# A change to a kernel

A Trainium2 kernel in raw Bass. Each change is traced through the code before it is run; then its result is given, and at the end why.

## The inputs

From the reference program:

~~~python
kernel_name = 'mk_decoder_postln_d2_seqx_r4_bc47c2'
~~~

The reference program's inputs, by name, type and shape:

~~~text
x: float32 [8, 100, 256]
ctx_1024: float32 [8, 361, 256]
mask_Bx1xSxS2_ik1: int32 [8, 1, 100, 361]
L0_attn_Wa_w: float32 [64, 256]
L0_attn_Wa_b: float32 [64]
L0_attn_B_w: float32 [64, 256]
L0_attn_C_w: float32 [256, 64]
L0_attn_D_w: float32 [256, 256]
L0_xattn_Wq: float32 [256, 256]
L0_xattn_bq: float32 [256]
L0_xattn_Wk: float32 [256, 256]
L0_xattn_bk: float32 [256]
L0_xattn_Wv: float32 [256, 256]
L0_xattn_bv: float32 [256]
L0_xattn_Wo: float32 [256, 256]
L0_xattn_bo: float32 [256]
L0_ffn_gate_w: float32 [8, 256]
L0_ffn_expert_w: float32 [8, 256, 256]
L0_ffn_expert_b: float32 [8, 256]
L0_ffn_combine_w: float32 [256, 256]
L1_attn_norm_w: float32 [4, 256]
L1_attn_W_in: float32 [4, 1024, 256]
L1_attn_conv_w: float32 [4, 512, 4]
L1_attn_conv_b: float32 [4, 512]
L1_attn_W_x: float32 [4, 96, 512]
L1_attn_W_dt: float32 [4, 512, 64]
L1_attn_b_dt: float32 [4, 512]
L1_attn_A_log: float32 [4, 512, 16]
L1_attn_D: float32 [4, 512]
L1_attn_W_out: float32 [4, 256, 512]
L1_xattn_Wq: float32 [256, 256]
L1_xattn_bq: float32 [256]
L1_xattn_Wk: float32 [256, 256]
L1_xattn_bk: float32 [256]
L1_xattn_Wv: float32 [256, 256]
L1_xattn_bv: float32 [256]
L1_xattn_Wo: float32 [256, 256]
L1_xattn_bo: float32 [256]
L1_ffn_clip_x: float32 [1]
L1_ffn_clip_down: float32 [1]
L1_ffn_w_gate: float32 [704, 256]
L1_ffn_w_up: float32 [704, 256]
L1_ffn_w_down: float32 [256, 704]
~~~

## The kernel

This version passes the check below. Parts that the changes do not touch are left out, as marked.

~~~python
from contextlib import ExitStack
import concourse.bass as bass
from concourse import mybir
ALU = mybir.AluOpType
ACT = mybir.ActivationFunctionType
F32 = mybir.dt.float32
BF16 = mybir.dt.bfloat16
I32 = mybir.dt.int32
AX = mybir.AxisListType
RMAX = bass.bass_isa.ReduceOp.max
B, S, D = 8, 100, 256
SK = 361
T = B * S
P = 128
KD = D // P
NST = 64
# ... lines 17 to 19 left out
E, TOP = 8, 2
# ... lines 21 to 26 left out
GT = GB * S
I = 704
# ... lines 29 to 36 left out
SET_EXP_TANH = 0
# ... lines 38 to 50 left out
SLOWEST = 1e-27
AT = {
    "K": (0, 1),
    "K1": (6, 7),
    "V0": (2, 3, 4),
# ... lines 56 to 61 stand in the diff
    "N1": 6,
    "N1e": 8,
    "XT": 9,
    "LG": 10,
    "G": 11,
    "E": (10, 11, 12, 13),
# ... lines 68 to 142 left out
        self.eng, self.sem, self.n = eng, sem, 0
# ... lines 144 to 148 left out
class Region:
    def __init__(self, tensor, at=0):
        self.t, self.at = tensor, at
    def take(self, *shape, dtype=F32):
        n = 1
        for s in shape:
            n *= s
        words = n if dtype != BF16 else (n + 1) // 2
        a = self.t[:, self.at:self.at + words]
        self.at += words
        if dtype != F32:
            a = a.bitcast(dtype)
        if len(shape) == 2:
            a = a.rearrange("p (a b) -> p a b", a=shape[0])
        elif len(shape) == 3:
            a = a.rearrange("p (a b c) -> p a b c", a=shape[0], b=shape[1])
        elif len(shape) == 4:
            a = a.rearrange("p (a b c d) -> p a b c d", a=shape[0], b=shape[1], c=shape[2])
        return a
class AttnRows:
# ... lines 169 to 180 left out
    def take_queries(self, region):
        self.x1 = region.take(2, D)
        self.x2T = region.take(2, KD * S)
        self.mk = region.take(2, SK, dtype=I32)
        self.mb = region.take(2, SK + 1, dtype=BF16)
        self.vm = region.take(2, SK)
def decoder(nc, inp, out):
    ctx = ExitStack()
    with ctx:
        def sem(name):
            return ctx.enter_context(nc.semaphore(name))
        def sb(name, shape, dt=F32):
            return ctx.enter_context(nc.sbuf_tensor(name, shape, dt))
        ps = ctx.enter_context(nc.psum_tensor("ps", [P, 8, 512], F32))
        psf = ps[:, :, :].rearrange("p k n -> p (k n)")
        x_tok = sb("x_tok", [S, B, D])
        xm = sb("xm", [S, B, D])
        ident = sb("ident", [P, P])
        identb = sb("identb", [P, P], BF16)
        cst = sb("cst", [P, 4])
        ones_row = sb("ones_row", [1, P])
        wq, wk, wv = (sb(n, [P, KD, D]) for n in ("wq", "wk", "wv"))
        wo = sb("wo", [P, 4, D])
        bq, bk = sb("bq", [P, KD]), sb("bk", [P, KD])
        bvb, bob = sb("bvb", [P, D]), sb("bob", [S, D])
        head8, head_rows = sb("head8", [P, H // KD]), sb("head_rows", [P, 2])
        stat = sb("stat", [P, 4, 24])
        WORDS = 45400
        arena = sb("arena", [P, WORDS])
        front = Region(arena)
        front_rows = AttnRows()
        front_rows.take_inputs(front)
        front_rows.take_scores(front)
        front_rows.take_results(front)
        front_rows.take_queries(front)
        qT_in = front.take(KD, T)
        xT0 = front.take(KD, T)
        hst = front.take(T)
        dec = front.take(T)
        wa, wb = front.take(KD, NST), front.take(KD, NST)
        cw_, dw_ = front.take(D), front.take(KD, D)
# ... lines 222 to 228 stand in the diff
        so = front.take(2, 2 * D)
        mx = front.take(2, D)
        mxT = front.take(2, KD * S)
        ltri = front.take(E, E)
        cmp1, cmp2, probs = front.take(E, E), front.take(E, E), front.take(2, E)
        spread = front.take(P)
# ... lines 235 to 242 left out
        assert front.at <= mam.at
# ... lines 244 to 248 left out
        tail = Region(arena, max(mam.at, front.at))
# ... lines 250 to 271 left out
        wg_q, wu_q = ffn.take(IC, D, dtype=BF16), ffn.take(IC, D, dtype=BF16)
        wd_q = ffn.take(KD, I, dtype=BF16)
        wgT, wuT = ffn.take(KD, I, dtype=BF16), ffn.take(KD, I, dtype=BF16)
        wdT = ffn.take(IC, D, dtype=BF16)
        xT5 = ffn.take(KD, T)
        xqT = ffn.take(KD, T, dtype=BF16)
# ... lines 278 to 280 left out
        hh = ffn.take(IC, T)
        hq = ffn.take(IC, T, dtype=BF16)
        sil = ffn.take(2, GT)
        sdb = ffn.take(D)
        fo = ffn.take(4, D)
# ... lines 286 to 292 stand in the diff
        ab_full, dec_ready, h_ready, y_full, z1_ready, xt_full, xt_ready, xo_ready = (sem(n) for n in (
            "ab_full", "dec_ready", "h_ready", "y_full", "z1_ready", "xt_full", "xt_ready", "xo_ready"))
        z1_out = sem("z1_out")
        hstat = sb("hstat", [P, 2, 5, QUAD])
# ... lines 297 to 303 stand in the diff
            k, r = divmod(g - at, H)
            return (k + 1,) if r == 0 and 0 <= k + 1 < B else ()
        def fin(g, at):
            k, r = divmod(g - at, H)
            return (k - 1,) if r == 0 and 0 <= k - 1 < B else ()
        def keys_at(g, layer):
            for c in range(KD):
                for b in pre(g, AT["K"][c]):
                    if b != 1 or layer == 0:
                        yield b, c
                if layer == 1 and g == AT["K1"][c]:
                    yield 1, c
        def values_at(g, layer):
            for kc in range(KC):
                for b in pre(g, AT["V0"][kc]):
                    if b == 0:
                        yield b, kc
                for b in pre(g, AT["V"][layer][kc]):
# ... lines 322 to 327 left out
        class Attn:
            def __init__(self, layer, rows):
                self.layer = layer
                self.steps = STEPS if layer == 0 else STEPS[H:]
# ... lines 332 to 345 left out
                n = f"a{layer}_"
                self.ctx_in = [sem(n + "ctx_in0"), sem(n + "ctx_in1")]
                self.prod_full = sem(n + "prod_full")
# ... lines 349 to 363 left out
                self.place = {k: n for n, k in enumerate(self.order())}
            def order(self):
                L0 = self.layer == 0
                for g in self.steps:
                    n, i = divmod(g - QUAD, QUAD)
                    if i and has_quad(n):
                        yield n // QUADS, f"T{n % QUADS}{i - 1}"
                    for b, c in keys_at(g, self.layer):
# ... lines 372 to 413 left out
            def wait_full(self, eng, b, name):
                if (b, name) not in self.place:
                    p_full(eng, ROUNDS - 1, "a" + name)
                else:
                    eng.wait_ge(self.prod_full, self.place[b, name] + 1)
            def wait_free(self, eng, b, name):
# ... lines 420 to 423 left out
                if self.layer == 1 and k in (1, 2):
# ... lines 425 to 438 left out
        def load_attn(sp, layer):
            for dst, name in ((wq, "Wq"), (wk, "Wk"), (wv, "Wv"), (wo, "Wo"), (bq, "bq"), (bk, "bk")):
                sp.dma_start(dst[:], inp[f"L{layer}_{name}"]).then_inc(ld_attn, 16)
            sp.dma_start(bvb[:, :], inp[f"L{layer}_bv"].to_broadcast([P, D])).then_inc(ld_attn, 16)
            sp.dma_start(bob[:, :], inp[f"L{layer}_bo"].to_broadcast([S, D])).then_inc(ld_attn, 16)
        def load_ctx(sp, a, b, par):
            if b >= 2:
                a.wait_full(sp, b - 2, "V2")
            sp.dma_start(a.ctxT[:, par], inp["ctxT"][b]).then_inc(a.ctx_in[par], 16)
            if a.layer == 1:
                if b >= 2:
                    sp.wait_ge(a.mask_ready, b - 1)
                sp.dma_start(a.mk[0:S, par], inp["mask"][b]).then_inc(a.ctx_in[par], 16)
# ... lines 452 to 472 left out
        def norm_root(pool, par, many=1):
            G_ = nc.gpsimd
# ... lines 475 to 481 left out
            mark(G_.tensor_scalar(v, var, LN_EPS, 1.0, ALU.add, ALU.mult), 1)
            mark(G_.tensor_tensor(y, v, cst[0:S, 3:4].rearrange("p (o a) -> p o a", o=1).to_broadcast([S, many, 1]),
                                  ALU.pow), 2)
            mark(G_.tensor_tensor(t, y, y, ALU.mult), 3)
            mark(G_.tensor_tensor(t, t, v, ALU.mult), 4)
            mark(G_.tensor_scalar(t, t, -0.5, 1.5, ALU.mult, ALU.add), 5)
            G_.tensor_tensor(y, y, t, ALU.mult).then_inc(n_root, 1)
        def norm_end(dve, par, z, dst, done, again=False):
            norms.ended += not again
            st = stat[0:S, par]
# ... lines 492 to 497 stand in the diff
                name=nc.get_next_instruction_name(), act_func_set_id=which, engine=mybir.EngineType.Activation))
        def mm(outp, lhsT, rhs, first, last):
            return nc.tensor.matmul(outp, lhsT, rhs, start=first, stop=last)
        def pe_k(pe, a, b, par, c):
            if c == 0:
                half = 8 * (a.layer + 1)
# ... lines 504 to 507 left out
            for k in range(KD):
                last = mm(o, wk[:, k, c * P:(c + 1) * P], a.ctxT[:, par, k], k == 0, k == KD - 1)
            last.then_inc(a.made(b, n), 1)
        def pe_v(pe, a, b, par, kc):
            n = f"V{kc}"
            a.wait_free(pe, b, n)
            o = ps[0:rows(kc), a.bank(b, n), 0:D]
            for k in range(KD):
                last = mm(o, a.ctxT[:, par, k, kc * P:kc * P + rows(kc)], wv[:, k, :], k == 0, k == KD - 1)
            last.then_inc(a.made(b, n), 1)
        def pe_q(pe, a, b, par):
# ... lines 519 to 524 stand in the diff
                    last = mm(o, wq[:, k, c * P:(c + 1) * P], rhs, k == 0, k == KD - 1)
                last.then_inc(a.made(b, n), 1)
        def head_of(qd, i):
            c, e = divmod(qd, 2)
            return 8 * c + 2 * i + e
        def pe_scores(pe, a, n):
            b, qd = divmod(n, QUADS)
            par = b % 2
            if qd == 0:
                for name in ("K1", "Q0", "Q1"):
                    a.wait_read(pe, b, name)
                if a.layer == 1:
                    pe.wait_ge(a.mask_ready, b + 1)
            if a.layer == 1 and n == 0:
# ... lines 539 to 541 left out
            for i in range(QUAD):
                r = slice(32 * i, 32 * i + 32)
                last = mm(ps[0:S, i, 0:SK], a.qm[r, par, qd], a.kT[r, par, qd // 2], True, a.layer == 0)
            if a.layer == 1:
                for i in range(QUAD):
                    last = mm(ps[0:S, i, 0:SK], identb[0:S, 0:S], a.mb[0:S, par, 0:SK], False, True)
            last.then_inc(a.s_full, 1)
        def pe_probs(pe, a, n, r):
            b, qd = divmod(n, QUADS)
            name = f"T{qd}{r}"
# ... lines 552 to 558 left out
            last.then_inc(a.prod_full, 1)
        def pe_values(pe, a, n):
            b, qd = divmod(n, QUADS)
            for r in range(KC):
                a.wait_read(pe, b, f"T{qd}{r}")
# ... lines 564 to 566 left out
            for kc in range(KC):
                for i in range(QUAD):
                    last = mm(ps[32 * i:32 * i + 32, 4, qd * S:(qd + 1) * S],
# ... lines 570 to 572 left out
        def pe_sums(pe, a, b):
            pe.wait_ge(a.cT_ready, b + 1)
            a.wait_free(pe, b, "SM")
            mm(ps[:, a.bank(b, "SM"), 0:4 * S], spread, a.cT[:, b % 2], True, True).then_inc(a.prod_full, 1)
        def pe_o(pe, a, b, par):
            if a.layer == 0:
# ... lines 579 to 582 left out
            for qd in range(4):
                last = mm(ps[0:S, a.bank(b, "O"), 0:D], a.cT[:, par, qd * S:(qd + 1) * S], wo[:, qd, :], qd == 0, qd == 3)
            last.then_inc(a.prod_full, 1)
# ... lines 586 to 591 left out
        def pe_logits(pe, a, b, par):
            a.wait_read(pe, b, "XT")
            a.wait_free(pe, b, "LG")
            for k in range(KD):
                last = mm(ps[0:S, a.bank(b, "LG"), 0:E], a.x2T[:, par, k * S:(k + 1) * S], gatew[:, k], k == 0, k == KD - 1)
            last.then_inc(a.prod_full, 1)
# ... lines 598 to 609 stand in the diff
            for k in range(KD):
                last = mm(ps[0:S, a.bank(b, "CM"), 0:D], mxT[:, par, k * S:(k + 1) * S], cmw[:, k, :], k == 0, k == KD - 1)
            last.then_inc(a.prod_full, 1)
        def pe_attn(pe, a, steps):
            for g in steps:
                n, i = divmod(g, QUAD)
                if i == 0:
                    if has_quad(n):
                        pe_scores(pe, a, n)
                    if a.layer == 1 and n < 2:
# ... lines 620 to 624 left out
                for b, c in keys_at(g, a.layer):
                    pe_k(pe, a, b, b % 2, c)
                for b, kc in values_at(g, a.layer):
                    pe_v(pe, a, b, b % 2, kc)
                if a.layer == 0:
                    for b in pre(g, AT["Q"]):
# ... lines 631 to 650 left out
                    for j in range(E // 2):
                        for b in fin(g, AT["E"][j]):
# ... lines 653 to 658 left out
                else:
                    for b in pre(g, AT["1XT"]):
                        pe.wait_ge(a.in_ready, b + 1)
                        pe_turn(pe, a, b, "XT", a.x1[0:S, b % 2])
                    for b in pre(g, AT["1Q"]):
                        a.wait_read(pe, b, "XT")
                        pe_q(pe, a, b, b % 2)
                    for b in fin(g, AT["1O"]):
                        pe_o(pe, a, b, b % 2)
                    if g == H * B + 6:
                        pe_ffn_weights(pe)
# ... lines 670 to 675 stand in the diff
                pe.wait_ge(xt_ready, b - 1)
            elif b == 0:
                pe.wait_ge(h_ready, G)
                pe.wait_ge(consts, N_CONST)
            for k in range(KD):
                last = nc.tensor.transpose(ps[:, 2 + b % 2, k * S:(k + 1) * S], x_tok[:, b, k * P:(k + 1) * P],
                                           ident[0:S, 0:S])
            last.then_inc(xt_full, 1)
# ... lines 684 to 696 left out
        def act_probs(act, a, n, r):
            b, qd = divmod(n, QUADS)
            name = f"T{qd}{r}"
# ... lines 700 to 703 left out
        def act_turn(act, a, b, name, dst, scale=1.0):
            a.wait_full(act, b, name)
            nc.scalar.activation(dst, ps[:, a.bank(b, name), 0:KD * S], ACT.Copy, scale=scale).then_inc(a.freed(b, name), 1)
        def act_attn(act, a, steps):
            for g in steps:
# ... lines 709 to 716 left out
                for b, c in keys_at(g, a.layer):
                    act_k(act, a, b, b % 2, c)
                if a.layer == 0:
# ... lines 720 to 733 left out
                    if g == AHEAD["aS"]:
                        table(act, SET_SILU)
                        am_silu(act, 0, 0)
                        table(act, SET_EXP_TANH)
# ... lines 738 to 742 left out
                    if g == AHEAD["aD"]:
                        table(act, SET_SOFTPLUS)
                        am_soft_first(act)
                        table(act, SET_EXP_TANH)
                    for b in fin(g, AT["XT"]):
                        act_turn(act, a, b, "XT", a.x2T[:, b % 2])
                    for b in fin(g, AT["LG"]):
                        st = stat[0:S, b % 2]
                        act.wait_ge(a.lg_ready, b + 1)
                        nc.scalar.activation(probs[0:S, b % 2], ps[0:S, a.bank(b, "LG"), 0:E], ACT.Exp,
                                             bias=st[:, 12:13], scale=1.0,
                                             accum_out=st[:, 13:14]).then_inc(a.freed(b, "LG"), 1)
                    for j in range(E // 2):
                        for b in fin(g, AT["E"][j]):
                            a.wait_full(act, b, f"E{j}")
                            wait(act, a.so_free, b * 4 + j - 1)
                            nc.scalar.activation(so[0:S, j % 2], ps[0:S, a.bank(b, f"E{j}"), :], ACT.Tanh,
# ... lines 760 to 762 left out
                else:
# ... lines 764 to 766 left out
                    for b in pre(g, AT["1XTc"]):
# ... lines 768 to 775 left out
        def act_xt(act, b):
            act.wait_ge(xt_full, b + 1)
            nc.scalar.activation(qT_in[:, :, b * S:(b + 1) * S],
                                 ps[:, 2 + b % 2, 0:KD * S].rearrange("p (k t) -> p k t", k=KD),
                                 ACT.Copy).then_inc(xt_ready, 1)
# ... lines 781 to 787 left out
        def gp_residual(pool, a, b):
            pool.wait_ge(a.in_ready, b + 1)
            nc.gpsimd.tensor_tensor(x_tok[:, b, :], a.x1[0:S, b % 2], bob[:, :], ALU.add).then_inc(xo2, 1)
        def pool_attn(pool, a):
            for g in a.steps:
                n, i = divmod(g, QUAD)
                if a.layer == 1 and i == 0 and has_quad(n - 1):
                    pool_scale(pool, a, n - 1, 2, 2)
# ... lines 796 to 801 stand in the diff
                    if g == AHEAD["gN"]:
                        gm_root_first(pool)
                        gm_rates(pool, 0)
                    if g == AHEAD["gD"]:
                        for c in range(CD):
# ... lines 807 to 810 left out
                else:
                    for b in pre(g, AT["1x"]):
                        norm_root(pool, b % 2)
                    for b in pre(g, AT["1xe"]):
                        gp_residual(pool, a, b)
                    for b in fin(g, AT["1N"]):
# ... lines 817 to 848 stand in the diff
            ffn_pool(pool)
        def dve_v(dve, a, b, par, kc):
            n = f"V{kc}"
            r = rows(kc)
            a.wait_full(dve, b, n)
            if kc == 0:
                wait(dve, a.av_full, (b - 1) * QUADS)
            nc.vector.tensor_tensor(a.vv[0:r, par, kc * H:(kc + 1) * H, 0:DK],
                                    ps[0:r, a.bank(b, n), 0:D].rearrange("p (h d) -> p h d", h=H),
                                    bvb[0:r, :].rearrange("p (h d) -> p h d", h=H), ALU.add).then_inc(a.freed(b, n), 1)
        def dve_q(dve, a, b, par):
            for c in range(KD):
                n = f"Q{c}"
                a.wait_full(dve, b, n)
                nc.vector.scalar_tensor_tensor(
                    a.qm[:, par, 2 * c:2 * c + 2],
                    ps[:, a.bank(b, n), 0:S].rearrange("p (o t) -> p o t", o=1).to_broadcast([P, 2, S]), bq[:, c:c + 1],
                    head_rows[:, :].rearrange("p (h o) -> p h o", o=1).to_broadcast([P, 2, S]), ALU.add,
                    ALU.mult).then_inc(a.freed(b, n), 1)
        def dve_scale(dve, a, n, i, k):
            dve.wait_ge(a.exp_ready, n * QUAD + i + k)
            st = hstat[0:S, n % 2]
            if a.layer == 0:
# ... lines 872 to 895 left out
        def dve_sums(dve, a, b):
            a.wait_full(dve, b, "SM")
            c = a.cT[:, b % 2]
            nc.vector.scalar_tensor_tensor(c, ps[:, a.bank(b, "SM"), 0:4 * S], 2.0, c, ALU.add,
                                           ALU.mult).then_inc(a.freed(b, "SM"), 1)
        def dve_gates(dve, a, b, par):
# ... lines 902 to 906 left out
            pj = pr.rearrange("p (o j) -> p o j", o=1).to_broadcast([S, E, E])
            pe_ = pr.rearrange("p (e o) -> p e o", o=1).to_broadcast([S, E, E])
# ... lines 909 to 911 left out
            step(nc.vector.tensor_tensor(cmp1[0:S], cmp1[0:S], cmp2[0:S], ALU.add))
            step(nc.vector.tensor_reduce(st[:, 16:24], cmp1[0:S], AX.X, ALU.add))
            step(nc.vector.scalar_tensor_tensor(pr, st[:, 16:24], float(TOP), pr, ALU.is_lt, ALU.mult))
        def dve_mix(dve, a, b, par, j):
            m, pr = mx[0:S, par], probs[0:S, par]
            dve.wait_ge(a.th_ready, b * 4 + j + 1)
            nc.vector.scalar_tensor_tensor(so[0:S, j % 2], so[0:S, j % 2], 1.0, ps[0:S, a.bank(b, f"E{j}"), :],
                                           ALU.add, ALU.mult).then_inc(a.freed(b, f"E{j}"), 1)
            a.wait_read(dve, b, f"E{j}")
            for e in (2 * j, 2 * j + 1):
# ... lines 922 to 925 left out
                ins = nc.vector.scalar_tensor_tensor(m, src, pr[:, e:e + 1], m, ALU.mult, ALU.add)
                if e % 2:
                    ins.then_inc(a.so_free, 1)
                    dve.wait_ge(a.so_free, b * 4 + j + 1)
                else:
                    step(ins)
# ... lines 932 to 939 stand in the diff
            norm_start(b % 2, z)
        def query_rows(dve, a, b):
            t = a.x1[0:S, b % 2]
            p_read(dve, ROUNDS - G + b // GB, f"O{b % GB // 2}")
            if b >= 2:
                a.wait_read(dve, b - 2, "XT")
                dve.wait_ge(xo2, b - 1)
            step(nc.vector.tensor_tensor(t, x_tok[:, b, :], xm[:, b, :], ALU.add))
            norm_start(b % 2, t)
        def dve_attn(dve, a, steps):
            V = nc.vector
            for g in steps:
                dve_quad(dve, a, g)
                if a.layer == 1:
                    for b in pre(g, 2):
                        dve_mask(dve, a, b, b % 2)
                for b, kc in values_at(g, a.layer):
                    dve_v(dve, a, b, b % 2, kc)
                if a.layer == 0:
                    for b in pre(g, AT["Qc"]):
# ... lines 960 to 969 left out
                    for b in fin(g, AT["LG"]):
                        a.wait_full(dve, b, "LG")
                        V.tensor_reduce(stat[0:S, b % 2, 12:13], ps[0:S, a.bank(b, "LG"), 0:E], AX.X, ALU.max,
# ... lines 973 to 975 left out
                    for j in range(E // 2):
                        for b in fin(g, AT["M"][j]):
                            dve_mix(dve, a, b, b % 2, j)
                    for b in fin(g, AT["N2"]):
                        z = a.zt[0:S, b % 2]
                        a.wait_full(dve, b, "CM")
                        V.tensor_tensor(z, ps[0:S, a.bank(b, "CM"), 0:D], a.x2[0:S, b % 2],
                                        ALU.add).then_inc(a.freed(b, "CM"), 1)
                        a.wait_read(dve, b, "CM")
                        norm_start(b % 2, z)
                    for b in fin(g, AT["N2e"]):
                        norm_end(dve, b % 2, a.zt[0:S, b % 2], x_tok[:, b, :], a.y_ready)
                        dve.wait_ge(a.y_ready, b + 1)
                        V.tensor_copy(xm[:, b, :], x_tok[:, b, :]).then_inc(a.out_ready, 1)
                else:
                    for b in pre(g, AT["1x"]):
                        query_rows(dve, a, b)
                    for b in pre(g, AT["1xe"]):
# ... lines 994 to 998 left out
                    for b in pre(g, AT["1Qc"]):
# ... lines 1000 to 1006 left out
                    for b in fin(g, AT["1A"]):
# ... lines 1008 to 1010 left out
                        V.tensor_copy(x_tok[:, b, :], a.x2[0:S, b % 2]).then_inc(a.out_ready, 1)
# ... lines 1012 to 1077 left out
        def sp_weights(sp, l):
            sp.dma_start(w_in, inp["w_in"][l]).then_inc(ld_w, 16)
            sp.dma_start(w_x, inp["w_x"][l]).then_inc(ld_w, 16)
            sp.dma_start(w_dt[0:RK, :], inp["w_dt"][l]).then_inc(ld_w, 16)
            sp.dma_start(small, inp["small"][l]).then_inc(ld_w, 16)
            sp.dma_start(dsk[:, l % 2], inp["dsk"][l]).then_inc(ld_w, 16)
        def sp_outputs(sp, l):
            sp.dma_start(w_out, inp["w_out"][l]).then_inc(ld_wo, 16)
# ... lines 1086 to 1129 left out
        def pm_turn(pe, m):
            pe.wait_ge(m_h, m + 1)
            for k in range(KD):
# ... lines 1133 to 1136 left out
                last.then_inc(p_made(m, f"T{k}"), 1)
# ... lines 1138 to 1153 left out
        def pm_dt(pe, m, c):
# ... lines 1155 to 1158 left out
            mm(ps[:, p_bank(m, n), 0:GT], w_dt[0:RK, c * P:(c + 1) * P], dbc[0:RK, :], True, True).then_inc(p_made(m, n), 1)
# ... lines 1160 to 1183 left out
        def guest_pe(pe, u):
            a = attn[1]
            for c in range(KD):
                if u == LAST["pK"][c]:
                    if c == 0:
                        pe.wait_ge(ld_attn, 2 * 16 * N_ATTN)
# ... lines 1190 to 1417 left out
        def gm_rstd(pool, m):
            s = msq[0:S]
            t, r0, tmp = s[:, 12:16], s[:, 8:12], s[:, 16:20]
            pool.wait_ge(m_rs, m + 1)
            nc.gpsimd.tensor_scalar(t, s[:, 0:4], 1.0 / D, LN_EPS, ALU.mult, ALU.add).then_inc(m_rstd, 1)
            nc.gpsimd.tensor_tensor(tmp, r0, r0, ALU.mult).then_inc(m_rstd, 1)
# ... lines 1424 to 1426 left out
            nc.gpsimd.tensor_scalar(tmp, tmp, -0.5, 1.5, ALU.mult, ALU.add).then_inc(m_rstd, 1)
            pool.wait_ge(m_rstd, 5 * m + 4)
            nc.gpsimd.tensor_tensor(nrm4[0:S, :], r0, tmp, ALU.mult).then_inc(m_rstd, 1)
        def gm_root_first(pool):
            s = msq[0:S]
            t, r0, tmp = s[:, 12:16], s[:, 8:12], s[:, 16:20]
            power = cst[0:S, 3:4].to_broadcast([S, GB])
            pool.wait_ge(m_rs, 1)
            nc.gpsimd.tensor_scalar(t, s[:, 0:4], 1.0 / D, LN_EPS, ALU.mult, ALU.add).then_inc(m_root, 1)
            pool.wait_ge(m_root, 1)
            nc.gpsimd.tensor_tensor(r0, t, power, ALU.pow).then_inc(m_root, 1)
            pool.wait_ge(m_root, 2)
            nc.gpsimd.tensor_tensor(tmp, r0, r0, ALU.mult).then_inc(m_root, 1)
# ... lines 1440 to 1442 left out
            nc.gpsimd.tensor_scalar(tmp, tmp, -0.5, 1.5, ALU.mult, ALU.add).then_inc(m_root, 1)
            pool.wait_ge(m_root, 5)
            nc.gpsimd.tensor_tensor(nrm4[0:S, :], r0, tmp, ALU.mult).then_inc(m_rstd, 5)
# ... lines 1446 to 1526 left out
        def vm_unit(dve, unit):
# ... lines 1528 to 1530 left out
            for h in range(2):
# ... lines 1532 to 1536 left out
                if on_dve(unit):
                    nc.vector.tensor_tensor_scan(a, a, bx[:, unit % BX, w], 0.0, ALU.mult, ALU.add).then_inc(m_scan, 1)
# ... lines 1539 to 1541 left out
                else:
                    nc.vector.tensor_tensor_scan(y, a, bx[:, unit % BX, w], 0.0, ALU.mult, ALU.add).then_inc(m_scan, 1)
# ... lines 1544 to 1571 left out
        xo2 = sem("xo2")
        def attn1_sync(sp):
# ... lines 1574 to 1578 left out
            for dst, name in ((wg_f[0:IP], "w_gate"), (wu_f[0:IP], "w_up"), (wd_f, "w_down")):
                sp.dma_start(dst, inp[name]).then_inc(ld_ffn, 16)
            sp.dma_start(clip[:, :], inp["clip"].to_broadcast([P, 2])).then_inc(ld_ffn, 16)
# ... lines 1582 to 1648 left out
        def pe_peak(pe, k):
# ... lines 1650 to 1652 left out
            mm(ps[:, 7, P:P + 1], ones_row[:, :], top[:, k:k + 1], True, True).then_inc(f_amaxed, 1)
# ... lines 1654 to 1691 left out
        def ffn_act(act):
            act.wait_ge(ld_ffn, 16 * 4)
            nc.scalar.activation(clip[:, :], clip[:, :], ACT.Sigmoid).then_inc(f_sig, 1)
# ... lines 1695 to 1720 left out
        def quantise_weight(dve, part):
# ... lines 1722 to 1725 left out
            if part == 0:
                if w == 0:
                    dve.wait_ge(ld_ffn, 16 * 4)
# ... lines 1729 to 1732 left out
            for c in range((part - 1) * n // 2, part * n // 2):
                vstep.mark(V.tensor_scalar(f[:, c], f[:, c], inv[:, c:c + 1], ROUND, ALU.mult, ALU.add))
            h = slice((part - 1) * n // 2, part * n // 2)
            vstep.settle()
            step(V.tensor_scalar(f[:, h], f[:, h], ROUND + QMAX, ROUND - QMAX - 1, ALU.min, ALU.max))
            V.tensor_scalar(q[:, h], f[:, h], -ROUND, None, ALU.add).then_inc(f_wq, 1)
# ... lines 1739 to 1747 left out
        def ffn_dve(dve):
# ... lines 1749 to 1755 left out
            for g in range(G):
                x = xT5[:, :, g * GT:(g + 1) * GT]
                step(V.tensor_scalar(x, x, rx, ROUND, ALU.mult, ALU.add))
# ... lines 1759 to 1774 left out
            for n in range(FU):
                g, c = divmod(n, IC)
                h = hh[0:IP, c, g * GT:(g + 1) * GT]
                V.tensor_scalar(h, h, rhx[0:IP], ROUND, ALU.mult, ALU.add).then_inc(f_r1, 1)
            dve.wait_ge(f_sdb, 1)
            step(V.tensor_scalar(sdb[0:S, :], ps[0:S, 6, 0:D], shx[0:S], None, ALU.mult))
            for b in range(B):
# ... lines 1782 to 1786 left out
                step(V.tensor_tensor(z, z, x_tok[:, b, :], ALU.add))
# ... lines 1788 to 1792 left out
            ffn_out(dve, B - 1)
        def ffn_out(dve, b):
            if b >= 4:
                dve.wait_ge(f_stored[b % 4], 16 * (b // 4))
            norm_end(dve, b % 4, zs[b % 4], fo[0:S, b % 4], f_out, b % 2 == 1)
# ... lines 1798 to 1837 stand in the diff
            pe.wait_ge(ld_attn, 16 * N_ATTN)
            pe_attn(pe, a, EARLY)
# ... lines 1840 to 1846 stand in the diff
            ffn_pe(pe)
# ... lines 1848 to 1854 stand in the diff
                nc.scalar.activation(
# ... lines 1856 to 1868 stand in the diff
            ffn_act(act)
        @block.gpsimd
        def _(pool):
            z = nc.gpsimd.memset
            z(ident[:, :], 0.0).then_inc(pool_steps, 1)
# ... lines 1874 to 1876 left out
            for m in (ident, identb):
                nc.gpsimd.affine_select(out=m[:, :], in_=m[:, :], compare_op=ALU.not_equal, fill=1.0, base=0,
                                        pattern=[[-1, P]], channel_multiplier=1).then_inc(consts, 1)
            nc.gpsimd.affine_select(out=ltri, in_=ltri, compare_op=ALU.is_ge, fill=1.0, base=0,
                                    pattern=[[-1, E], [1, E]], channel_multiplier=0).then_inc(consts, 1)
            z(cst[:, 0:1], LN_EPS).then_inc(consts, 1)
            z(cst[:, 1:2], 1.0).then_inc(consts, 1)
            z(cst[:, 2:3], 1.5).then_inc(consts, 1)
            z(ones_row[:, :], 1.0).then_inc(consts, 1)
            z(dec[0:NST, :], 0.0).then_inc(consts, 1)
            z(front_rows.es[:, :, :], 0.0).then_inc(consts, 1)
            z(front_rows.vv[:, :, :, :], 0.0).then_inc(consts, 1)
            z(head8[:, :], DK ** -0.5).then_inc(consts, 1)
            z(spread, 0.0).then_inc(consts, 1)
            z(cst[:, 3:4], -0.5).then_inc(consts, 1)
            pool.wait_ge(consts, 13)
            z(front_rows.vv[:, :, :, DK:DK + 1], 1.0).then_inc(consts, 1)
            nc.gpsimd.affine_select(out=spread.rearrange("p (i d) -> p i d", i=QUAD),
                                    in_=spread.rearrange("p (i d) -> p i d", i=QUAD),
                                    compare_op=ALU.not_equal, fill=-1.0, base=-DK, pattern=[[-32, QUAD], [0, 32]],
                                    channel_multiplier=1).then_inc(consts, 1)
            nc.gpsimd.affine_select(out=head8[:, :], in_=head8[:, :], compare_op=ALU.is_ge, fill=0.0, base=0,
                                    pattern=[[-DK, H // KD]], channel_multiplier=1).then_inc(consts, 1)
            pool.wait_ge(consts, 16)
            nc.gpsimd.affine_select(out=head8[:, :], in_=head8[:, :], compare_op=ALU.is_ge, fill=0.0,
                                    base=DK - 1, pattern=[[DK, H // KD]], channel_multiplier=-1).then_inc(consts, 1)
            pool_front(pool)
        @block.vector
        def _(dve):
            a = attn[0]
            dve.wait_ge(consts, N_CONST)
            step(nc.vector.tensor_reduce(head_rows[:, :], head8[:, :].rearrange("p (i e) -> p e i", e=2), AX.X, ALU.add))
            for g in range(G):
                dve.wait_ge(dec_ready, g + 1)
# ... lines 1911 to 1922 stand in the diff
                    norm_end(dve, 1 - b % 2, a.zt[0:S, 1 - b % 2], x_tok[:, b - 1, :], z1_out)
# ... lines 1924 to 1930 stand in the diff
            ffn_dve(dve)
def kernel(**inputs):
    import numpy as np
    import concourse.bacc as bacc
# ... lines 1935 to 1941 left out
    def heads_padded(w):
        o = np.zeros((4, 32, 2, 2, D), w.dtype)
        o[:, :DK] = w.reshape(2, 4, 2, DK, D).transpose(1, 3, 0, 2, 4)
        return o.reshape(P, 4, D)
    lay = {
        "xT": chunked(a["x"].reshape(T, D).T),
        "x_tok": a["x"].transpose(1, 0, 2),
        "WaT": chunked(a["L0_attn_Wa_w"].T), "BwT": chunked(a["L0_attn_B_w"].T),
        "Wab": a["L0_attn_Wa_b"].reshape(NST, 1), "CwT": a["L0_attn_C_w"].T, "DwT": chunked(a["L0_attn_D_w"].T),
        "ctxT": a["ctx_1024"].transpose(0, 2, 1).reshape(B, KD, P, SK).transpose(0, 2, 1, 3),
        "mask": a["mask_Bx1xSxS2_ik1"].reshape(B, S, SK),
        "gateT": chunked(a["L0_ffn_gate_w"].T),
        "expT": chunked(a["L0_ffn_expert_w"].reshape(E * D, D).T),
        "exb": a["L0_ffn_expert_b"].reshape(1, E * D),
        "combT": chunked(a["L0_ffn_combine_w"].T),
# ... lines 1957 to 1971 left out
    for n in (0, 1):
        for m in ("Wq", "Wk", "Wv", "Wo"):
            w = a[f"L{n}_xattn_{m}"]
            w = w.T if n == 0 else w
# ... lines 1976 to 1982 left out
    for name, v in lay.items():
        v = np.ascontiguousarray(v)
        arrays[f"in_{name}"] = v
        aps[name] = nc.dram_tensor(f"in_{name}", v.shape, mybir.dt.from_np(v.dtype), kind="ExternalInput").ap()
    out = nc.dram_tensor("out_0", (B, S, D), F32, kind="ExternalOutput").ap()
# ... lines 1988 to 1990 left out
~~~

## The check

Each version is built for the chip and then run in the instruction-level simulator with its race detector on. The run must end, and the outputs must be finite and agree with the reference within bounds. A version can fail by a data race, a semaphore race, a deadlock, NaN or inf, wrong values, a read of memory that it has not written, or a refusal by the build. The simulator fills memory that was never written with NaN and refuses most reads of bytes that still belong to an earlier tile. The race detector takes semaphore waits and drains, with what follows from them, as order. Queue order serves between TensorE's matmuls and transposes, except in the row-tile case below; on another engine it does not order a compute instruction's write after an earlier compute instruction's read, whatever the distance. It also counts as data races, when nothing orders them, two engines on one PSUM bank and 32-partition quadrant, reads included; two matmuls from different row tiles of one tiling mode into one bank and quadrant; and two Pool instructions in which different Q7 cores both read or both write the same 16 partitions, the cores being counted from each operand's start partition. A wait on an engine's compute instruction covers its earlier compute instructions. Most reads of SBUF or PSUM bytes last written under another tensor's name are refused, padding included.

## Change 1, to the kernel above

~~~diff
--- before.py
+++ after.py
@@ -56,6 +56,7 @@
     "V": ((8, 18, 19), (10, 13, 14)),
     "Q": 9,
     "Qc": 9,
+    "xo": 14,
     "C": 4,
     "SM": 5,
     "O": 6,
@@ -222,7 +223,8 @@
         wab = front.take(1)
         gatew = front.take(KD, E)
         exw = front.take(KD, E * D)
-        exb = front.take(E * D)
+        exb = front.take(E * D // P)
+        exp3 = front.take(3, E * D // P, dtype=BF16)
         exb3 = front.take(E * D, dtype=BF16)
         ones3 = front.take(S, dtype=BF16)
         cmw = front.take(KD, D)
@@ -286,7 +288,10 @@
         assert idle.at <= idle_end, (idle.at, idle_end)
         assert ffn.at <= idle_start, (ffn.at, idle_start)
         bc_dram = nc.dram_tensor("bc_scratch", (G, 2, NS, GT), F32)
-        ld_ssm, ld_attn, ld_moe, ld_ffn = (sem(n) for n in ("ld_ssm", "ld_attn", "ld_moe", "ld_ffn"))
+        exb_dram = nc.dram_tensor("exb_scratch", (3, E * D), BF16)
+        ld_attn, ld_moe, ld_ffn = (sem(n) for n in ("ld_attn", "ld_moe", "ld_ffn"))
+        ld_ab, ld_x1, ld_wab, ld_cd, ld_tok = (sem(n) for n in ("ld_ab", "ld_x1", "ld_wab", "ld_cd", "ld_tok"))
+        ld_exb, exb_out, exb_back = sem("ld_exb"), sem("exb_out"), sem("exb_back")
         consts = sem("consts")
         dve_steps, act_steps, pool_steps = sem("dve_steps"), sem("act_steps"), sem("pool_steps")
         n_stat, n_step, n_root = sem("n_stat"), sem("n_step"), sem("n_root")
@@ -297,7 +302,8 @@
         anyv = sb("anyv", [P, 4])
         astep, vstep = Steps(nc.scalar, act_steps), Steps(nc.vector, dve_steps)
         N_CONST = 17
-        N_ATTN, N_MOE = 8, 4
+        N_ATTN, N_MOE = 8, 3
+        YBANK, YBEHIND = (4, 5, 0, 1, 4, 0, 1, 4), (None, None, None, None, 0, 2, 3, 4)
         STEPS = range(-H, H * (B + 1) + 6)
         EARLY, REST = STEPS[:5], STEPS[5:]
         def pre(g, at):
@@ -492,6 +498,7 @@
             dve.wait_ge(n_root, norms.ended)
             nc.vector.tensor_scalar(dst, z, st[:, 6:7], st[:, 9:10], ALU.subtract, ALU.mult).then_inc(done, 1)
         held = sb("held", [1, 1])
+        warm = sb("warm", [1, 1])
         a_bias = sem("a_bias")
         def table(act, which):
             act.add_instruction(mybir.InstLoadActFuncSet(
@@ -519,6 +526,8 @@
             for c in range(KD):
                 n = f"Q{c}"
                 a.wait_free(pe, b, n)
+                if a.layer == 0:
+                    pe.wait_ge(xt_ready, b + 1)
                 o = ps[:, a.bank(b, n), 0:S]
                 for k in range(KD):
                     rhs = (qT_in[:, k, bass.ds(b * S, S)] if a.layer == 0 else a.x2T[:, par, k * S:(k + 1) * S])
@@ -598,12 +607,12 @@
         def pe_experts(pe, a, b, par, j):
             n = f"E{j}"
             if b == 0 and j == 0:
-                pe.wait_ge(a_bias, 10)
+                pe.wait_ge(exb_back, 16)
             a.wait_free(pe, b, n)
             o = ps[0:S, a.bank(b, n), :]
             for k in range(KD):
                 mm(o, a.x2T[:, par, k * S:(k + 1) * S], exw[:, k, j * 2 * D:(j + 1) * 2 * D], k == 0, False)
-            mm(o, ones3[0:65, :], exb3[0:65, j * 2 * D:(j + 1) * 2 * D], False, True).then_inc(a.prod_full, 1)
+            mm(o, ones3[0:3, :], exb3[0:3, j * 2 * D:(j + 1) * 2 * D], False, True).then_inc(a.prod_full, 1)
         def pe_combine(pe, a, b, par):
             a.wait_read(pe, b, "MT")
             a.wait_free(pe, b, "CM")
@@ -670,6 +679,11 @@
                     for b in fin(g, AT["1FT"]):
                         pe.wait_ge(a.x_ready, b + 1)
                         pe_turn(pe, a, b, "FT", a.x2[0:S, b % 2])
+        def pe_direct(pe, b):
+            if YBEHIND[b] is not None:
+                pe.wait_ge(z1_ready, YBEHIND[b] + 1)
+            for k in range(KD):
+                mm(ps[0:S, YBANK[b], 0:D], xT0[:, k, b * S:(b + 1) * S], dw_[:, k, :], k == 0, False)
         def pe_xt(pe, b):
             pe.wait_ge(z1_out, b + 1)
             if b >= 2:
@@ -796,6 +810,9 @@
                 if a.layer == 1 and i == 2 and has_quad(n):
                     pool_scale(pool, a, n, 0, 2)
                 if a.layer == 0:
+                    for b in pre(g, AT["xo"]):
+                        pool.wait_ge(xt_full, b + 1)
+                        nc.gpsimd.tensor_tensor(x_tok[:, b, :], x_tok[:, b, :], bob[:, :], ALU.add).then_inc(xo_ready, 1)
                     for at in ("N1", "N2"):
                         for b in fin(g, AT[at]):
                             norm_root(pool, b % 2)
@@ -817,32 +834,24 @@
                         norm_root(pool, b % 2)
         def pool_bias_parts(pool):
             G_ = nc.gpsimd
-            def cast(n, r0, r1):
-                G_.tensor_scalar(exb3[r0:r1, :], exb[r0:r1, :], 1.0, 1.0, ALU.mult, ALU.mult).then_inc(a_bias, 1)
+            def cast(k, n):
+                G_.tensor_scalar(exp3[:, k], exb, 1.0, 1.0, ALU.mult, ALU.mult).then_inc(a_bias, 1)
                 pool.wait_ge(a_bias, n)
-            def left(n, r0, r1):
-                G_.tensor_tensor(exb[r0:r1, :], exb[r0:r1, :], exb3[r0:r1, :], ALU.subtract).then_inc(a_bias, 1)
+            def left(k, n):
+                G_.tensor_tensor(exb, exb, exp3[:, k], ALU.subtract).then_inc(a_bias, 1)
                 pool.wait_ge(a_bias, n)
-            G_.memset(ones3[0:65, :], 0.0).then_inc(a_bias, 1)
-            for k, r in enumerate((0, 32, 64)):
-                pool.wait_ge(a_bias, k + 1)
-                G_.memset(ones3[r:r + 1, :], 1.0).then_inc(a_bias, 1)
-            pool.wait_ge(a_bias, 4)
-            pool.wait_ge(ld_moe, 16 * N_MOE)
-            cast(5, 0, 65)
-            left(6, 0, 65)
-            cast(7, 32, 64)
-            cast(8, 64, 65)
-            left(9, 64, 65)
-            cast(10, 64, 65)
+            pool.wait_ge(ld_exb, 16)
+            cast(0, 1)
+            left(0, 2)
+            cast(1, 3)
+            left(1, 4)
+            cast(2, 5)
+            G_.memset(ones3[0:3, :], 1.0).then_inc(a_bias, 1)
         def pool_front(pool):
+            pool_bias_parts(pool)
             for b in range(B):
                 norm_root(pool, b % 2)
             pool.wait_ge(ld_attn, 16 * N_ATTN)
-            for b in range(B):
-                pool.wait_ge(xt_full, b + 1)
-                nc.gpsimd.tensor_tensor(x_tok[:, b, :], x_tok[:, b, :], bob[:, :], ALU.add).then_inc(xo_ready, 1)
-            pool_bias_parts(pool)
             pool_attn(pool, attn[0])
             mam_pool(pool)
             attn1_pool(pool)
@@ -932,8 +941,7 @@
         def dve_resid(dve, a, b):
             z = a.zt[0:S, b % 2]
             a.wait_full(dve, b, "O")
-            if a.layer == 1:
-                dve.wait_ge(xo2, b + 1)
+            dve.wait_ge(xo2 if a.layer == 1 else xo_ready, b + 1)
             nc.vector.tensor_tensor(z, ps[0:S, a.bank(b, "O"), 0:D], x_tok[:, b, :],
                                     ALU.add).then_inc(a.freed(b, "O"), 1)
             a.wait_read(dve, b, "O")
@@ -1798,40 +1806,48 @@
         block = ctx.enter_context(nc.Block())
         @block.sync
         def _(sp):
-            sp.dma_start(xT0[:, :, :], inp["xT"]).then_inc(ld_ssm, 16)
-            for dst, name in ((wa, "WaT"), (wb, "BwT"), (wab[0:NST, :], "Wab"), (cw_[0:NST, :], "CwT"), (dw_, "DwT")):
-                sp.dma_start(dst, inp[name]).then_inc(ld_ssm, 16)
-            sp.dma_start(x_tok[:, :, :], inp["x_tok"]).then_inc(ld_ssm, 16)
+            sp.dma_start(xT0[:, :, 0:GT], inp["xT"][:, :, 0:GT]).then_inc(ld_ab, 16)
+            sp.dma_start(wa, inp["WaT"]).then_inc(ld_ab, 16)
+            sp.dma_start(wb, inp["BwT"]).then_inc(ld_ab, 16)
+            sp.dma_start(xT0[:, :, GT:T], inp["xT"][:, :, GT:T]).then_inc(ld_x1, 16)
+            sp.dma_start(wab[0:NST, :], inp["Wab"]).then_inc(ld_wab, 16)
+            sp.dma_start(dw_, inp["DwT"]).then_inc(ld_cd, 16)
+            sp.dma_start(cw_[0:NST, :], inp["CwT"]).then_inc(ld_cd, 16)
+            sp.dma_start(x_tok[:, :, :], inp["x_tok"]).then_inc(ld_tok, 16)
+            sp.dma_start(exb, inp["exb"].rearrange("o (p c) -> (o p) c", p=P)).then_inc(ld_exb, 16)
             sp.dma_start(front_rows.ctxT[:, 0], inp["ctxT"][0]).then_inc(attn[0].ctx_in[0], 16)
             load_attn(sp, 0)
             sp.dma_start(gatew, inp["gateT"]).then_inc(ld_moe, 16)
             sp.dma_start(exw, inp["expT"]).then_inc(ld_moe, 16)
-            sp.dma_start(exb[0:65, :], inp["exb"].to_broadcast([65, E * D])).then_inc(ld_moe, 16)
             sp.dma_start(cmw, inp["combT"]).then_inc(ld_moe, 16)
             load_ctx(sp, attn[0], 1, 1)
+            sp.wait_ge(a_bias, 6)
+            sp.dma_start(exb_dram[:, :].rearrange("k (p c) -> p k c", p=P), exp3).then_inc(exb_out, 16)
+            sp.wait_ge(exb_out, 16)
+            sp.dma_start(exb3[0:3, :], exb_dram[:, :]).then_inc(exb_back, 16)
             ctx_rest(sp, attn[0])
             mam_sync(sp)
             attn1_sync(sp)
         @block.tensor
         def _(pe):
-            pe.wait_ge(ld_ssm, 16 * 7)
             for g in range(G):
+                if g == 0:
+                    pe.wait_ge(ld_ab, 16 * 3)
+                else:
+                    pe.wait_ge(ld_x1, 16)
                 t = slice(g * GT, (g + 1) * GT)
                 for j, w in enumerate((wa, wb)):
                     for k in range(KD):
                         last = mm(ps[0:NST, 2 * g + j, 0:GT], w[:, k, :], xT0[:, k, t], k == 0, k == KD - 1)
                 last.then_inc(ab_full, 1)
+            pe.wait_ge(ld_cd, 16 * 2)
+            pe_direct(pe, 0)
+            pe_direct(pe, 1)
             for b in range(B):
-                if b == 0:
-                    pe.wait_ge(h_ready, 1)
-                if b >= 2:
-                    pe.wait_ge(z1_ready, b - 1)
-                t = slice(b * S, (b + 1) * S)
-                o = ps[0:S, b % 2, 0:D]
-                for k in range(KD):
-                    mm(o, xT0[:, k, t], dw_[:, k, :], k == 0, False)
                 pe.wait_ge(h_ready, b // GB + 1)
-                mm(o, hst[0:NST, t], cw_[0:NST, :], False, True).then_inc(y_full, 1)
+                mm(ps[0:S, YBANK[b], 0:D], hst[0:NST, b * S:(b + 1) * S], cw_[0:NST, :], False, True).then_inc(y_full, 1)
+                if b + 2 < B:
+                    pe_direct(pe, b + 2)
                 if b >= 2:
                     pe_xt(pe, b - 2)
             a = attn[0]
@@ -1840,7 +1856,6 @@
             pe_xt(pe, B - 2)
             pe_xt(pe, B - 1)
             pe.wait_ge(ld_moe, 16 * N_MOE)
-            pe.wait_ge(xt_ready, B)
             pe_attn(pe, a, REST)
             mam_pe(pe)
             attn1_pe(pe)
@@ -1848,7 +1863,9 @@
         @block.scalar
         def _(act):
             a = attn[0]
-            act.wait_ge(ld_ssm, 16 * 7)
+            act.wait_ge(consts, 5)
+            nc.scalar.activation(warm[0:1, 0:1], cst[0:1, 1:2], ACT.Sigmoid)
+            act.wait_ge(ld_wab, 16)
             act.wait_ge(consts, N_CONST)
             for g in range(G):
                 act.wait_ge(ab_full, g + 1)
@@ -1856,13 +1873,13 @@
                     dec[0:NST, g * GT:(g + 1) * GT].rearrange("p (b t) -> p b t", b=GB)[:, :, 1:S],
                     ps[0:NST, 2 * g, 0:GT].rearrange("p (b t) -> p b t", b=GB)[:, :, 1:S],
                     ACT.Sigmoid, bias=wab[0:NST, 0:1], scale=1.0).then_inc(dec_ready, 1)
+            table(act, SET_EXP_TANH)
             for b in range(B - 2):
                 act_xt(act, b)
             act.wait_ge(ld_attn, 16 * N_ATTN)
             act_attn(act, a, EARLY)
             for b in range(B - 2, B):
                 act_xt(act, b)
-            table(act, SET_EXP_TANH)
             act_attn(act, a, REST)
             mam_act(act)
             attn1_act(act)
@@ -1911,12 +1928,12 @@
                 t = slice(g * GT, (g + 1) * GT)
                 nc.vector.tensor_tensor_scan(hst[0:NST, t], dec[0:NST, t], ps[0:NST, 2 * g + 1, 0:GT], 0.0,
                                              ALU.mult, ALU.add).then_inc(h_ready, 1)
-            dve.wait_ge(ld_ssm, 16 * 7)
+            dve.wait_ge(ld_tok, 16)
             for b in range(B):
                 z = a.zt[0:S, b % 2]
                 dve.wait_ge(y_full, b + 1)
                 wait(dve, z1_out, b - 1)
-                nc.vector.tensor_tensor(z, ps[0:S, b % 2, 0:D], x_tok[:, b, :], ALU.add).then_inc(z1_ready, 1)
+                nc.vector.tensor_tensor(z, ps[0:S, YBANK[b], 0:D], x_tok[:, b, :], ALU.add).then_inc(z1_ready, 1)
                 dve.wait_ge(z1_ready, b + 1)
                 norm_start(b % 2, z)
                 if b:
@@ -1924,7 +1941,6 @@
             dve.wait_ge(ld_attn, 16 * N_ATTN)
             dve_attn(dve, a, EARLY)
             norm_end(dve, 1, a.zt[0:S, 1], x_tok[:, B - 1, :], z1_out)
-            dve.wait_ge(xo_ready, B)
             dve_attn(dve, a, REST)
             mam_dve(dve)
             attn1_dve(dve)
~~~

### Trace

1. Hunks in order.
- AT gains `"xo": 14`.
- `exb` becomes [P, 16]. `exp3` [P, 3, 16] bf16 is new, with DRAM `exb_scratch` (3, 2048).
- `ld_ssm` splits into `ld_ab, ld_x1, ld_wab, ld_cd, ld_tok`. New: `ld_exb, exb_out, exb_back`.
- `N_MOE` goes 4 to 3; `YBANK`, `YBEHIND` are added.
- `warm` [1,1] is added.
- `pe_q` waits on `xt_ready` per batch.
- `pe_experts` uses 3 bias rows and waits on `exb_back`.
- `pe_direct` is added.
- Pool adds `bob` inside `pool_attn` and computes the bias parts first.
- `dve_resid` waits on `xo_ready` per batch.
- The sync, tensor, scalar and vector blocks follow suit. PE and DVE lose their `xt_ready, B` and `xo_ready, B` waits before REST.

2. Bias parts, shapes. E*D = 2048, so E*D // P = 16. `take(3, 16, dtype=BF16)` gives 48 elements in 24 words, and the bitcast gives 48 again. The load `"o (p c) -> (o p) c"` gives [128, 16]. The store `"k (p c) -> p k c"` gives [128, 3, 16], like `exp3`. The reload fills `exb3[0:3, :]` from (3, 2048). Element p*16+c returns to column p*16+c, so the shapes close.

3. Bias parts, order. `pool.wait_ge(ld_exb, 16)`, then cast(0,1), left(0,2), cast(1,3), left(1,4), cast(2,5) each wait for their own count. The memset of `ones3[0:3]` makes `a_bias` 6. Sync waits for 6, stores, waits `exb_out` 16, and reloads into `exb_back` 16. The Trainium skill's DMA page makes the full completion count the ordering between dependent DMAs, and it is waited on. PE waits for `exb_back` 16, so through sync it also has `ones3`. The sum of three bf16 parts is the same decomposition as before. Closed.

4. Could Pool and sync lock? Sync issues the `exb` load before any wait, and `load_ctx(..., 1, 1)` skips its `b >= 2` waits. Pool therefore reaches 6 without help from PE. `N_MOE` is 3, and three loads increment `ld_moe`: gatew, exw, cmw. Closed.

5. The warm activation. Printed `consts` increments: two from ident and identb, ltri 3, cst0 4, cst1 5. Continuing, cst2 6, ones_row 7, dec 8, es 9, vv 10, head8 11, spread 12, cst3 13, which agrees with `pool.wait_ge(consts, 13)`. So `consts` 5 covers `cst[:, 1:2]`. `warm` has no other user. Moving `table(act, SET_EXP_TANH)` ahead leaves the sigmoids before it and copies after it. The ScalarE page puts copy in every set.

6. Split loads. GT = GB*S with the h waits on `b // GB + 1`; GB is 4 if G is 2, as banks `2*g+j` and `xT0[:, :, GT:T]` suit. g=0 needs `ld_ab` 48 from three loads; g=1 needs `ld_x1` 16. `pe_direct` follows `ld_cd` 32, covering dw_ and cw_. ACT waits for `ld_wab`, DVE for `ld_tok`. Every reader has its writer.

7. Y banks. The a/b products use banks 0,1 (g=0) and 2,3 (g=1).
- b=0 and 1 go to banks 4 and 5, free at this point.
- After `h_ready` 1, `pe_direct(2)` writes bank 0. ACT's read of it came before `dec_ready` 1, which came before the scan. `pe_direct(3)` writes bank 1, whose reader was that scan.
- b=4, bank 4, waits `z1_ready` 1 (reader of b=0).
- b=5, bank 0, waits 3 (reader of b=2).
- b=6, bank 1, waits 4 (reader of b=3).
- b=7, bank 4, waits 5 (reader of b=4).
Each open group has its own bank, so no start clears another group's bits. Closed.

8. Does `pe_direct(7)` waiting `z1_ready` 5 before `pe_xt(3)` lock? z1(4) needs y_full 5, already issued at b=4, and `z1_out` 3 from DVE and Pool roots, which need no transpose. It does not lock.

9. Pool's `xo`. The head layout gives H=16. `pre(g, 14)` yields b=0 at g=-2, b=1 at g=14, b=7 at g=110. It waits `xt_full` b+1, so PE has finished reading x_tok[b]; `z1_out` orders the earlier DVE write before that. The O product of b is at fin 6, g = 6+16(b+1), so 22 for b=0. `dve_resid` waits `xo_ready` b+1, and Pool reaches xo(b) before its N1 root of b. Neither race nor deadlock appears.

10. The removed `pe.wait_ge(xt_ready, B)`. What did it guard besides `qT_in`? `pe_xt(b)` writes `ps[:, 2 + b % 2, ...]` and `act_xt(b)` reads it: b=6 in bank 2, b=7 in bank 3. `pe_scores` writes `ps[0:S, i, 0:SK]` for i=0..3, which includes banks 2 and 3. The old wait for 8 put both reads before all of REST.

11. What now orders them? PE's last transposes wait `xt_ready` 5 and 6, for b=6 and b=7. In REST, g=-11 onward, `pe_q` for b=0 comes at g=9-16=-7 and waits only `xt_ready` 1. `pe_q` for b=1 comes at g=9. `pe_scores` for n=0 comes at g=0, where `i == 0`, first in the step. Thus PE itself knows only of `xt_ready` 6 at the first scores.

12. Can it know through its other waits? It calls `a.wait_read` on K1, Q0, Q1 of b=0. K1 of b=0 is at g=1-16=-15, inside EARLY (-16..-12). ACT runs `act_attn(act, a, EARLY)` before `for b in range(B - 2, B): act_xt(act, b)`, so K1's release precedes both copies and says nothing of them. Q0 and Q1 are released by DVE in `dve_q`, which waits only for the PE products. DVE's preceding `norm_end(7)` waits on Pool's root. V0..V2 of b=0 are also EARLY and released by DVE. None leads to `act_xt(6)` or `act_xt(7)`.

13. Does an omitted line close it? The omitted lines inside `pe_scores` follow a layer-1 test, and a wait on an earlier quad's exponentials would have nothing to name at n=0. The AHEAD guest work in PE's steps is not printed; the printed lines give no wait reaching ACT's last copies before g=0. `wait_free` for Q0 concerns earlier products in its bank, all from EARLY.

14. Consequence. PE's scores(0) matmuls on partitions 0..99 of banks 2 and 3 are unordered with ACT's reads of all 128 partitions there. The PSUM page calls TensorE write against ScalarE read in one bank and quadrant a collision, and an early overwrite would also spoil the queries of b=6 and b=7. That ACT copies are probably finished in time gives no order to the detector.

15. The remaining removal, DVE's `xo_ready, B`, is covered by the new wait in `dve_resid`. The first `xm` copy for b is after that residual.

16. Ranking: one fault stands, met at the first scores of layer 0: banks 2 and 3, ACT's `act_xt(6)` and `act_xt(7)` against `pe_scores(0)`. The forecast is a data race, with doubt left only by unprinted waits.

Verdict before the run: it fails with a data race (chance of passing: 14 in 100).

### Result

The version failed with a data race.

~~~text
PsumBankConflict: PSUM bank conflict (core 0): PE WRITE(ps) and the earlier Activation READ(ps) both use PSUM bank 2, partitions 0-31, and nothing orders them: the earlier instruction is Activation instruction #12 and engine PE is only synchronized with Activation instructions through #11.
Prior Instruction I-5694 : ACT Activation wait:S[xt_full]>=7 out=[dt.float32@arena_set+17374:[[45400, 128], [800, 2], [1, 100]]] in=[dt.float32@ps_set+1024:[[4096, 128], [1, 200]], 0, 1, 0] func=ActivationFunctionType.Copy  update:S[xt_ready]++1
Current Instruction I-440 :  PE Matmult out=[dt.float32@ps_set+1024:[[4096, 100], [1, 361]]] in=[dt.float32@arena_set+2905600:[[45400, 32], [1, 361]], dt.float32@arena_set+2910116:[[45400, 32], [1, 100]]] start_tensor_calc=True stop_tensor_calc=True tile_size=(32, 128) tile_position=(64, 0) 
~~~

## Trying a fix

Steps 10 to 14 found this fault. Activation instruction #12, waiting `xt_full` 7, is `act_xt(6)` on bank 2; the PE matmul is `pe_scores(0)`, i=2, as `tile_position=(64, 0)` shows. A repair can supply `xt_ready` 8 before those scores, covering bank 3 too.

~~~diff
--- before.py
+++ after.py
@@ -540,4 +540,6 @@
             b, qd = divmod(n, QUADS)
             par = b % 2
+            if a.layer == 0 and n == 0:
+                pe.wait_ge(xt_ready, B)
             if qd == 0:
                 for name in ("K1", "Q0", "Q1"):
~~~

The wait for `xt_ready` 8 puts both last ACT copies before any layer 0 score, and keeps the per-batch waits in `pe_q`. ACT makes those copies before its REST steps, and PE has already issued both transposes, so no cycle arises. Later scores follow in PE order. The remaining risk is a second fault, hidden so far, in the Pool additions, the three-row bias product or an unprinted bank user; none shows in the printed lines. Chance of passing: 85 in 100.

The patched version passed the check.

The pass confirms that `xt_ready` 8 before the first scores orders the reported pair; the patched version was not run on a chip. This cures the fault. The scores in banks 0 and 1 wait too, though the two copies read banks 2 and 3, so their overlap with the copies is given up. The query products of b = 0, at g = -7, keep their own wait for `xt_ready` 1. The wait could also stand in `pe_attn`, before its first `pe_scores` call.

## Why change 1 failed

Two engines on one PSUM bank and 32-partition quadrant need an order between them, whichever bytes they touch. The check states this, and the Trainium skill's PSUM page calls a TensorE write beside a ScalarE read there a collision that gives wrong data. Before the change, `pe.wait_ge(xt_ready, B)` ahead of `pe_attn(pe, a, REST)` gave that order. A chip would be harmed if the two accesses overlapped, or if the scores were written before the copy had read the bank; how often either would happen was not measured.

The trace in hindsight. The forecast of a data race was right. Steps 10 to 12 decided it and hold: they give the banks of the last two copies, the wait that released them, and the waits of the first scores that do not reach them.

Step 13 left open whether omitted lines or guest work supplied an order; the result shows that nothing did before the reported matmul. Its "all from EARLY" for the bank of Q0 rested on the unprinted `bank` and `wait_free`. Step 6 took GB from an unprinted G.

The patched version keeps the bias parts, the Y banks and the Pool additions of `bob`, so its pass supports the closures in those steps. The half of step 14 on bank 3 is not named by the message, but the same wait covers it.

To carry over. When a blanket semaphore wait is replaced by a per-batch wait at one consumer, list every buffer and PSUM bank the old wait released, and find for each the next writer and what still orders it after the old reads, be it its own wait or one that it inherits.
